# A change to a kernel

A Trainium2 kernel in raw Bass. Each change is traced through the code before it is run; then its result is given, and at the end why.

## The inputs

From the reference program:

~~~python
kernel_name = 'mk_perceiver_d1_seqx_r4_e1e522'
~~~

The reference program's inputs, by name, type and shape:

~~~text
x: float32 [64, 64, 256]
ctx_768: float32 [64, 256, 192]
L0_xattn_Wv: float32 [128, 256]
L0_xattn_bv: float32 [128]
L0_xattn_Wt: float32 [128, 192]
L0_xattn_bt: float32 [128]
L0_attn_wq: float32 [256, 256]
L0_attn_bq: float32 [256]
L0_attn_wk: float32 [256, 256]
L0_attn_bk: float32 [256]
L0_attn_wv: float32 [256, 256]
L0_attn_bv: float32 [256]
L0_attn_wo: float32 [256, 256]
L0_attn_bo: float32 [256]
L0_ffn_router_w: float32 [256, 14]
L0_ffn_w1: float32 [14, 256, 512]
L0_ffn_b1: float32 [14, 512]
L0_ffn_w2: float32 [14, 512, 256]
L0_ffn_b2: float32 [14, 256]
~~~

## The kernel

This version passes the check below. Parts that the changes do not touch are left out, as marked.

~~~python
from contextlib import ExitStack
import numpy as np
import concourse.bass as bass
from concourse import mybir
F32 = mybir.dt.float32
BF16 = mybir.dt.bfloat16
U32 = mybir.dt.uint32
I32 = mybir.dt.int32
ALU = mybir.AluOpType
ACT = mybir.ActivationFunctionType
AX = mybir.AxisListType
P = 128
B, S, D = 64, 64, 256
SC, DC, H = 256, 192, 128
NH, HD = 16, 16
E, F = 14, 512
NTOK = B * S
NT = NTOK // P
CB = DC - P
NB = NT // 2
# ... lines 21 to 23 left out
HC = P // HD
NPAIR = NH // 2
RG = P // 2
HG = RG // HD
VW = 2 * (HD + 1)
W2N = 16
W2C = E * FC * D // W2N
NSLOT = NTOK // P + E - 1
EVEN = -(-(NTOK // P + E // 2) // 4) * 4
REGION = NTOK + P
PAD0 = 8
REC = 264
R_RSTD, R_MEAN, R_VAR, R_PROB, R_TOK = D, D + 1, D + 2, D + 3, D + 4
NOWHERE = 1 << 20
# ... lines 38 to 43 stand in the diff
TURN = 4
GROUP = 4
DX = D + E
HEADT = 24
HEAD = -(-(HEADT * P - E * (P - 1)) // P)
LOOSE = 7
RECS = 8
LOG_SCALE = 2.0 ** -10
def need(engine, semaphore, value, most=None):
    if isinstance(value, int):
        if value <= 0:
            return
        if most is not None:
            value = min(value, most)
    engine.wait_ge(semaphore, value)
def run_steps(engine, step, first, last, lo=LO, hi=HI, turn=TURN):
    for i in range(first, lo):
        step(i, i % turn)
    with engine.Fori(0, (hi - lo) // turn) as n:
        for k in range(turn):
            step(n * turn + (lo + k), (lo + k) % turn)
    for i in range(hi, last):
        step(i, i % turn)
def live(t):
    return not isinstance(t, int) or 0 <= t < NT
def paired(t):
    return not isinstance(t, int) or 0 <= t < NB
# ... lines 71 to 78 left out
def arrivals(t, slot, ring, each):
    if isinstance(t, int):
        return each * (t // ring + 1)
    return (t - slot) * (each // ring) + each
# ... lines 83 to 86 left out
def build(nc, x, xT, ctxT, wvT, wtT, xb, wqT, wkT, avT, woT, bq, bk, bv, bo, boc, woN, routerT, w1, w2, b1T, b2, out):
    routed = nc.dram_tensor("routed", ((E + 1) * REGION, REC), F32).ap()
    deviations = nc.dram_tensor("deviations", (NB, P, 2), F32).ap()
    ctx = ExitStack()
    with ctx:
        def sb(name, shape, dtype=F32):
            return ctx.enter_context(nc.sbuf_tensor(name, shape, dtype))
        def sem(name):
            return ctx.enter_context(nc.semaphore(name))
# ... lines 96 to 105 left out
        def rows(t):
            return tok[:, bass.ds(t * D, D)]
# ... lines 108 to 145 left out
        std_b = arena[:, 2048:2048 + 4 * P].rearrange("p (s j) -> p s j", s=2)
        wvc_s = arena[:, 2048 + 4 * P:2048 + 4 * P + KC * H].rearrange("p (c h) -> p c h", c=KC)
        pair_rstd, pair_rvar, pair_std = (arena[:, 3072 + n * NT:3072 + (n + 1) * NT] for n in range(3))
# ... lines 149 to 153 left out
        vd = arena[:, 8192:8192 + 4 * NPAIR * VW].rearrange("p (s b n j) -> p s b n j", s=2, b=2, n=NPAIR)
# ... lines 155 to 162 left out
        pair_mv = sb("pair_mv", [P, 2, 2, 2])
        pair_vareps = sb("pair_vareps", [P, 2, 2])
        open_rstd = sb("open_rstd", [P, 2, 2])
        vnorm = sb("vnorm", [P, 2, 2])
        xn = sb("xn", [P, 2, D])
        xnT = sb("xnT", [P, 2, D])
        stats = sb("stats", [P, 2, 6])
        mv = sb("mv", [P, 2, 2, 2])
        mean = sb("mean", [P, NT])
        vareps = sb("vareps", [P, NT])
        rstd = sb("rstd", [P, NT])
# ... lines 174 to 180 stand in the diff
        smax = sb("smax", [P, NH])
        rsum = sb("rsum", [P, NH])
        o_n = sb("o_n", [P, D])
        ov = sb("ov", [P, D])
        dot = sb("dot", [P, NH])
        coef = sb("coef", [P, NH])
        along = sb("along", [P, D])
        o_f = sb("o_f", [P, 2, D])
        oT = sb("oT", [P, 2, D])
        stats3 = sb("stats3", [P, 6])
# ... lines 191 to 227 left out
        psum = ctx.enter_context(nc.psum_tensor("psum", [P, 8 * 512], F32))
        def bank(n, width=512):
            return psum[:, n * 512:n * 512 + width]
        fold = bank(1)[:, 400:400 + 4 * E].rearrange("p (n e) -> p n e", e=E)
        def turn_bank(t):
            return bank(5 if isinstance(t, int) and t < 2 else 1, D)
        def hid_bank(p):
            return bank(4 * (1 - p))
        def t_bank(p, b):
            return bank(4 + 2 * p + b)
# ... lines 238 to 244 stand in the diff
        y_out = [sem(f"y_out{n}") for n in range(4)]
        names = """
            first_made
            mask_made wv_in wt_in xb_in ctx_head_in consts_in zeroed consts_made vd_ones w2_in b2_in pads_out
            a_stats_raw a_stats a_vareps a_rstd a_std std_out a_xn a_xT_psum a_xT t_psum t_sbuf v_psum v_sbuf vsq_ok vnorm_unit
            vnorm_psum vnorm_sbuf dots_psum norms_kept norms_log norms_inv cos_sbuf tok_sum
            stats_raw stats_ok vareps_ok rstd_ok xn_ok xT_psum xT_ok qk_psum k_ok q_ok
            val_psum val_ok vv_ok vvsum_raw rvv_raw rvv_ok vd_ok kd_ok s_psum smax_ok centred exp_ok pT_psum pT_ok
            o_psum rsum_ok on_ok ov_ok dot_ok coef_ok along_ok of_ok oT_psum oT_ok wo_psum x3_ok
            bo_added stats3_raw stats3_ok vareps3_ok rstd3_ok std_ok l1_ok logit_ok
# ... lines 255 to 260 left out
        s = {n: sem(n) for n in names}
        block = ctx.enter_context(nc.Block())
        @block.sync
        def _(sp):
            rest = [(wq_s[:, :, :], wqT), (wk_s[:, :, :], wkT), (av_s[:, :, 0:D], avT), (wo_s[:, :, 0:D], woT),
                    (rt_s[:, :, :], routerT), (bq_s[:, :], bq), (bk_s[:, :], bk), (b1_s[:, :], b1T),
                    (woN_s[:, :, :], woN), (boc_s[:, :], boc),
                    (bv_s[:, :], bv.broadcast_to([P, D])), (bo_s[:, :], bo.broadcast_to([P, D]))]
            def load_x(i, k):
                need(sp, x_in[k], arrivals(i - 4, k, 4, 16))
                sp.dma_start(tok[:, bass.ds(i * 2 * D, 2 * D)].rearrange("p (j d) -> p j d", j=2),
                             x[bass.ds(i * 2 * P, 2 * P), :].rearrange("(j p) d -> p j d", j=2)).then_inc(x_in[k], 16)
            def load_tokens(i, k):
                if isinstance(i, int) and i == 6:
                    for to, source in rest:
                        sp.dma_start(to, source).then_inc(s["consts_in"], 16)
                if isinstance(i, int) and i == 0:
                    load_x(0, 0)
                    sp.dma_start(ctx_in_sb[:, 0, 0:2 * SC], ctxT[0, :, 0:2 * SC]).then_inc(s["ctx_head_in"], 16)
                    load_x(1, 1)
                    sp.dma_start(ctx_in_sb[:, 0, 2 * SC:CW], ctxT[0, :, 2 * SC:CW]).then_inc(ctx_in[0], 16)
                else:
                    need(sp, s["t_psum"], i - 3)
                    if not isinstance(i, int) or i >= TURNED:
                        sp.dma_start(xT_s[:, k], xT[bass.ds(i, 1)].rearrange("o p j -> (o p) j")).then_inc(ctx_in[k], 16)
                    sp.dma_start(ctx_in_sb[:, k], ctxT[bass.ds(i, 1)].rearrange("o p j -> (o p) j"))\
# ... lines 287 to 293 stand in the diff
            sp.wait_ge(s["zeroed"], ZEROED)
            def attention_moves(i, k):
                p = k % 2
                if isinstance(i, int) and i == LO - 1:
                    sp.wait_ge(s["cos_sbuf"], NB)
                if live(i):
                    need(sp, s["s_psum"], i - 1)
                if isinstance(i, int) and i >= LO + W2N:
                    sp.wait_ge(s["x3_ok"], E)
                    for e in range(2 * (i - LO - W2N), min(2 * (i - LO - W2N) + 2, E)):
                        sp.dma_start(b2_s[:, e * D:(e + 1) * D], b2[e:e + 1, :].broadcast_to([P, D]))\
                            .then_inc(s["b2_in"], 16)
# ... lines 306 to 317 stand in the diff
                    for r in range(RING):
                        sp.wait_ge(rec_out[r], arrivals(NT - RING + r, r, RING, 16))
                e = sp.value_load(expert_tab[0:1, bass.ds(i, 1)], min_val=0, max_val=E - 1)
                at = sp.value_load(base_tab[0:1, bass.ds(i, 1)], min_val=0, max_val=E * REGION)
                def load_record():
                    need(sp, s["g_y"], i - RECS + 1)
                    need(sp, s["g_token"], i - RECS + 1)
                    sp.dma_start(slot_rec[:, k, :], routed[bass.ds(at, P), :]).then_inc(rec_in[k], 16)
                def load_w1():
                    need(sp, s["g_hT_psum"], i - 3)
                    sp.dma_start(w1_s[:, k % 4, :], w1[bass.ds(e, 1)].rearrange("o p j -> (o p) j"))\
# ... lines 329 to 335 left out
                if isinstance(i, int) and i == part[1] - 1:
                    for t in range(i - 3, i + 1):
                        sp.wait_ge(y_out[t % 4], arrivals(t, t % 4, 4, 16))
            run_steps(sp, attention_moves, 0, NT - 1, LO, LO + W2N)
            sp.wait_ge(s["head_ok"], 2)
            sp.wait_ge(s["pads_out"], 16)
            for r in range(RING):
                sp.wait_ge(rec_out[r], arrivals(HEADT - RING + r, r, RING, 16))
            load_slot(0, 0, (0, EVEN))
            attention_moves(NT - 1, (NT - 1) % TURN)
            run_slots(sp, load_slot, 0, 0, used_tab, 1)
        @block.gpsimd
        def _(pool):
# ... lines 349 to 353 left out
            for tile, value in ((pair_rstd, LOG_SCALE ** 0.5), (pair_rvar, LOG_SCALE)):
                pool.memset(tile[:, 0:2 * TURNED], value).then_inc(s["vnorm_unit"], 1)
            def later_consts(i):
                if 4 <= i < 6:
                    half = 2 * NPAIR * VW
# ... lines 359 to 367 left out
                elif i == 2:
                    pool.memset(head_of[:, :, :], 1.0).then_inc(s["mask_made"], 1)
                    pool.wait_ge(s["mask_made"], 1)
                    pool.affine_select(out=head_of[:, :, :], in_=head_of[:, :, :], compare_op=ALU.is_gt, fill=0.0, base=1,
                                       pattern=[[-HD, HG], [-RG, 2]], channel_multiplier=1).then_inc(s["mask_made"], 1)
                    pool.wait_ge(s["mask_made"], 2)
                    pool.affine_select(out=head_of[:, :, :], in_=head_of[:, :, :], compare_op=ALU.is_gt, fill=0.0, base=HD,
                                       pattern=[[HD, HG], [RG, 2]], channel_multiplier=-1).then_inc(s["mask_made"], 1)
# ... lines 376 to 386 left out
            def context_step(j, k):
                p, q = k % 2, k % 2
                def deviation(n, p):
                    pair = bass.ds(n * 2, 2)
                    need(pool, s["a_stats"], n + 1)
                    need(pool, s["a_rstd"], n - 1)
                    need(pool, s["a_std"], n - TURNED - 1)
                    pool.tensor_scalar(pair_vareps[:, p], pair_mv[:, p, :, 1], LN_EPS, 1.0 / LOG_SCALE, ALU.add, ALU.mult)\
                        .then_inc(s["a_vareps"], 1)
                    need(pool, s["a_vareps"], n + 1)
                    pool.tensor_tensor(pair_rstd[:, pair], pair_vareps[:, p], mhalf[:, :].broadcast_to([P, 2]), ALU.pow)\
                        .then_inc(s["a_rstd"], 1)
                    need(pool, s["a_rstd"], n + 1)
                    pool.tensor_tensor(pair_rvar[:, pair], pair_rstd[:, pair], pair_rstd[:, pair], ALU.mult)
                    pool.tensor_tensor(pair_std[:, pair], pair_vareps[:, p], pair_rstd[:, pair], ALU.mult)\
                        .then_inc(s["a_std"], 1)
                n = j + TURNED
                if isinstance(j, int) and 0 <= n < TURNED:
                    need(pool, s["a_stats"], n + 1)
                    pool.tensor_tensor(pair_vareps[:, p], pair_mv[:, p, :, 1], eps[:, :].broadcast_to([P, 2]), ALU.add)\
                        .then_inc(s["a_vareps"], 1)
                    need(pool, s["a_vareps"], n + 1)
# ... lines 409 to 416 stand in the diff
                    need(pool, s["stats_ok"], b + 1)
                    pool.tensor_tensor(vareps[:, pair], mv[:, 1 - p, :, 1], eps[:, :].broadcast_to([P, 2]), ALU.add)\
                        .then_inc(s["vareps_ok"], 1)
                    pool.tensor_copy(mean[:, pair], mv[:, 1 - p, :, 0])
                    need(pool, s["vareps_ok"], b + 1)
                    pool.tensor_tensor(rstd[:, pair], vareps[:, pair], mhalf[:, :].broadcast_to([P, 2]), ALU.pow)\
                        .then_inc(s["rstd_ok"], 1)
                    need(pool, s["rstd_ok"], b + 1)
                    pool.tensor_tensor(std[:, pair], vareps[:, pair], rstd[:, pair], ALU.mult).then_inc(s["std_ok"], 1)
                if paired(j):
# ... lines 427 to 432 stand in the diff
                y, w, x = i - 3, i - 4, i - 9
                sent = [x] if live(x) else []
                if isinstance(i, int) and i >= HEADT + 5:
                    sent = [x for x in (2 * i - 38, 2 * i - 37) if x < HEADT]
                def settled(x, r):
                    grouped = x + GROUP - r % GROUP
                    need(pool, s["pos_ok"], grouped)
                    need(pool, s["prob_ok"], grouped)
                    need(pool, s["token_ok"], grouped)
                    need(pool, s["rstd3_ok"], grouped)
                def send(x, r):
                    if isinstance(x, int):
                        settled(x, r)
                    pool.indirect_dma_start(out=routed, out_offset=bass.IndirectOffsetOnAxis(ap=pos[:, r, :], axis=0),
# ... lines 447 to 449 left out
                if live(y):
                    need(pool, s["on_ok"], y + 1)
                    pool.tensor_tensor(ov[:, :], o_n[:, :], v_s[:, (k - 3) % 4, :], ALU.mult).then_inc(s["ov_ok"], 1)
                if live(y):
                    need(pool, s["coef_ok"], y + 1)
                    v_y = v_s[:, (k - 3) % 4, :].rearrange("p (h d) -> p h d", h=NH)
                    pool.tensor_tensor(along[:, :].rearrange("p (h d) -> p h d", h=NH), v_y,
                                       coef[:, :].unsqueeze(2).broadcast_to([P, NH, HD]), ALU.mult)\
                        .then_inc(s["along_ok"], 1)
                if live(w) and k % GROUP == GROUP - 1:
                    r = slice((k - 7) % RING, (k - 7) % RING + GROUP)
                    need(pool, s["stats3_ok"], w + 1)
                    pool.tensor_tensor(vareps3[:, :], rec[:, r, R_VAR], eps[:, :].broadcast_to([P, GROUP]), ALU.add)\
                        .then_inc(s["vareps3_ok"], GROUP)
                    pool.tensor_copy(rec[:, r, R_TOK].bitcast(U32), token_ids[:, bass.ds(w - 3, GROUP)])\
                        .then_inc(s["token_ok"], GROUP)
                    need(pool, s["vareps3_ok"], w + 1)
                    pool.tensor_tensor(rec[:, r, R_RSTD], vareps3[:, :], mhalf[:, :].broadcast_to([P, GROUP]), ALU.pow)\
                        .then_inc(s["rstd3_ok"], GROUP)
                if live(i):
                    need(pool, s["xn_ok"], i + 1)
# ... lines 471 to 473 left out
                if live(i):
                    need(pool, s["val_ok"], i + 1)
                    need(pool, s["vvsum_raw"], i)
                    pool.tensor_tensor(vv[:, :], v_s[:, k % 4, :], v_s[:, k % 4, :], ALU.mult).then_inc(s["vv_ok"], 1)
                return send
            run_steps(pool, context_step, -4, NB - 1, 6, 10)
# ... lines 480 to 482 left out
            context_step(NB - 1, NB - 1)
            attention_step(1, 1)
            context_step(NB, NB)
            run_steps(pool, attention_step, 2, NT + 2, RLO, RHI, RING)
            def expert_step(i, k, part):
# ... lines 488 to 491 left out
                if within(t, part):
                    need(pool, rec_in[n], arrivals(t, n, RECS, 16))
                    if not isinstance(t, int) or t >= 4:
                        need(pool, y_out[r], arrivals(t - 4, r, 4, 16))
# ... lines 496 to 499 left out
                if isinstance(i, int) and i == HEAD:
                    for n in range(HEAD - 3, HEAD):
                        pool.wait_ge(y_out[n % 4], arrivals(n, n % 4, 4, 16))
                pool.indirect_dma_start(
                    out=out, out_offset=bass.IndirectOffsetOnAxis(ap=token_of[:, q, :], axis=0),
# ... lines 505 to 523 left out
        def _(dve):
            dve.wait_ge(s["first_made"], 5)
            def ones_of_values():
                dve.wait_ge(s["zeroed"], ZEROED)
                for q in range(2):
                    for b in range(2):
                        dve.memset(vd[0:S, q, b, :, HD:HD + 1], 1.0).then_inc(s["vd_ones"], 1)
                        dve.memset(vd[S:P, q, b, :, VW - 1:VW], 1.0).then_inc(s["vd_ones"], 1)
                dve.memset(ends[:, :, :], 0.0).then_inc(s["vd_ones"], 1)
            def context_step(j, k):
# ... lines 534 to 536 left out
                def normalise():
                    need(dve, s["a_rstd"], t + 1)
                    need(dve, s["a_xT_psum"], t - 1)
                    for h in range(2):
                        made = dve.tensor_scalar(pair_xn[:, p, h * D:(h + 1) * D], rows(t * 2 + h), pair_mv[:, p, h, 0:1],
                                                 open_rstd[:, p, h:h + 1], ALU.subtract, ALU.mult)
                    made.then_inc(s["a_xn"], 1)
                def raw_statistics(n, r, p):
                    need(dve, x_in[r], arrivals(n, r, 4, 16))
                    need(dve, s["a_vareps"], n - 1)
                    for h in range(2):
                        raw = dve.bn_stats(pair_stats[:, p, h], rows(n * 2 + h))
                    raw.then_inc(s["a_stats_raw"], 1)
                def statistics(n, p):
                    need(dve, s["a_stats_raw"], n + 1)
                    for h in range(2):
                        whole = dve.bn_aggr(pair_mv[:, p, h, :], pair_stats[:, p, h])
                    whole.then_inc(s["a_stats"], 1)
                opening = isinstance(j, int) and j < 0
                if opening:
                    if paired(t):
                        normalise()
                    raw_statistics(j + TURNED, k, q)
                    statistics(j + TURNED, q)
                if isinstance(j, int) and j == 0:
                    normalise()
                if isinstance(j, int) and j == -3:
                    dve.wait_ge(s["csum_psum"], 1)
                    dve.scalar_tensor_tensor(wvc_s[:, :, :], bank(2, H).unsqueeze(1).broadcast_to([P, KC, H]), -1.0 / D,
                                             wv_s[:, :, :], ALU.mult, ALU.add).then_inc(s["centre_ok"], 1)
                if paired(v) and not (isinstance(v, int) and v < TURNED):
                    need(dve, s["v_psum"], v + 1)
                    need(dve, s["dots_psum"], v - 1)
                    need(dve, std_in[p], arrivals(v - TURNED, p, 2, 16))
                    if isinstance(v, int) and v == TURNED:
                        dve.wait_ge(s["first_made"], 6)
                    dve.scalar_tensor_tensor(vT[:, p, :].rearrange("f (h t) -> f h t", h=2),
                                             std_b[:, p, :].rearrange("f (t h) -> f h t", h=2), xbs_s[:, :],
                                             bank(p, 2 * P).rearrange("f (h t) -> f h t", h=2), ALU.mult, ALU.add)\
                        .then_inc(s["v_sbuf"], 1)
                def norm_of_v(j, q, column):
                    need(dve, s["vnorm_psum"], j + 1)
                    need(dve, s["norms_kept"], j - 1)
                    dve.tensor_tensor(vnorm[:, q, :], bank(column)[:, 2 * P:2 * P + 2], pair_rvar[:, bass.ds(j * 2, 2)],
                                      ALU.mult).then_inc(s["vnorm_sbuf"], 1)
                if paired(j) and not (isinstance(j, int) and j < TURNED):
                    need(dve, s["a_std"], j - TURNED + 1)
                    norm_of_v(j, q, q)
                if paired(b):
# ... lines 586 to 592 left out
                        whole = dve.bn_aggr(mv[:, p, h, :], stats[:, h, :])
                    whole.then_inc(s["stats_ok"], 1)
                if paired(j):
                    need(dve, s["dots_psum"], j + 1)
                    need(dve, s["norms_log"], j - 1)
                    need(dve, s["vnorm_sbuf"], j + 1)
                    for h in range(2):
                        kept = dve.tensor_scalar(norm[:, q, h * SC:(h + 1) * SC], bank(2)[:, h * SC:(h + 1) * SC],
                                                 vnorm[:, q, h:h + 1], LOG_SCALE * COS_EPS ** 2, ALU.mult, ALU.max)
                    kept.then_inc(s["norms_kept"], 1)
                if paired(v) and isinstance(v, int) and v < TURNED:
# ... lines 604 to 612 stand in the diff
                    dve.scalar_tensor_tensor(av_s[:, :, D:DX], fold[:, 0:1, :].broadcast_to([P, KC, E]), -1.0 / D,
                                             rt_s[:, :, :], ALU.mult, ALU.add).then_inc(s["centre_ok"], 1)
                    dve.wait_ge(s["centre_ok"], 2)
                    dve.tensor_tensor(bor_s[:, :, :], av_s[:, :, D:DX],
                                      boc_s[:, :].unsqueeze(2).broadcast_to([P, KC, E]), ALU.mult).then_inc(s["bor_ok"], 1)
                if isinstance(v, int) and v == NB - 2:
                    dve.wait_ge(s["fold_psum"], 1)
                    dve.tensor_copy(wo_s[:, :, D:DX], fold[:, 1:1 + KC, :]).then_inc(s["fold_ok"], 1)
                    dve.tensor_copy(lbias[:, :], fold[:, 3, :]).then_inc(s["fold_ok"], 1)
                    dve.wait_ge(s["fold_ok"], 2)
                if paired(j):
                    need(dve, s["norms_inv"], j + 1)
                    need(dve, s["tok_sum"], j - 1)
                    for h in range(2):
                        c = slice(h * SC, (h + 1) * SC)
                        made = dve.scalar_tensor_tensor(cos[:, q, c], rnorm[:, q, c], pair_rstd[:, bass.ds(j * 2 + h, 1)],
                                                        bank(3)[:, c], ALU.mult, ALU.mult)
                    made.then_inc(s["cos_sbuf"], 1)
                if isinstance(j, int) and j == NB - 4:
                    ones_of_values()
            def attention_step(i, k, parts=("tile", "ranked", "lcs", "routes", "probs"), aside=()):
# ... lines 634 to 645 left out
                o_ps = bank(7, NH * (HD + 1)).rearrange("p (h d) -> p h d", h=NH)
                rank_ps = bank(7)[:, 400:400 + GROUP * E].rearrange("p (t e) -> p t e", t=GROUP)
                def each(column):
                    return column.unsqueeze(2).broadcast_to([P, GROUP, E])
                experts = iota_e[:, :].unsqueeze(1).broadcast_to([P, GROUP, E])
                if live(y):
                    need(dve, s["o_psum"], y + 1)
                    dve.reciprocal(rsum[:, :], o_ps[:, :, HD]).then_inc(s["rsum_ok"], 1)
                if "counts" in aside:
                    aside["counts"]()
                if live(w):
                    need(dve, s["wo_psum"], w + 1)
                    need(dve, s["bo_added"], w + 1)
                    if not isinstance(w, int) or w >= RING:
                        need(dve, rec_out[r], arrivals(w - RING, r, RING, 16))
# ... lines 661 to 664 left out
                if live(y):
                    need(dve, s["rsum_ok"], y + 1)
                    dve.tensor_tensor(o_n[:, :].rearrange("p (h d) -> p h d", h=NH), o_ps[:, :, 0:HD],
                                      rsum[:, :].unsqueeze(2).broadcast_to([P, NH, HD]), ALU.mult)\
                        .then_inc(s["on_ok"], 1)
                if live(w):
                    need(dve, s["x3_ok"], w + 1)
                    dve.bn_stats(stats3[:, :], rec[:, r, 0:D]).then_inc(s["stats3_raw"], 1)
                if gather:
                    need(dve, s["logit_ok"], w + 1)
                    dve.tensor_reduce(lmax[:, :], logit[:, :, :], AX.X, ALU.max).then_inc(s["lmax_ok"], GROUP)
                if live(w):
                    need(dve, s["stats3_raw"], w + 1)
                def normalise(t, p):
                    if isinstance(t, int):
                        need(dve, s["std_ok"], t // 2 + 1 if t < RLO else NB)
# ... lines 681 to 688 stand in the diff
                    need(dve, s["rstd3_ok"], of_last)
                    need(dve, s["expl_ok"], of_last - GROUP)
                    dve.tensor_tensor(lcs[:, :, :], lc[:, :, :], each(rec[:, done, R_RSTD]), ALU.mult)\
                        .then_inc(s["lcs_ok"], GROUP)
                if ranks:
                    need(dve, s["rank_psum"], of_last)
                    dve.tensor_tensor(ranked[:, :, :], rank_ps, onehot[:, :, :], ALU.mult)\
                        .then_inc(s["ranked_ok"], GROUP)
                if gather:
                    need(dve, s["lmax_ok"], of_group)
                    dve.tensor_tensor(lc[:, :, :], logit[:, :, :], each(lmax[:, :]), ALU.subtract)\
# ... lines 700 to 740 left out
                if live(i):
                    need(dve, s["val_psum"], i + 1)
                    need(dve, s["along_ok"], i - 3)
                    dve.tensor_tensor(v_s[:, k % 4, :], bank(6, D), bv_s[:, :], ALU.add).then_inc(s["val_ok"], 1)
# ... lines 745 to 757 left out
                if live(i):
                    dve.scalar_tensor_tensor(l1[:, k % GROUP, :], bank(6)[:, D:DX], std[:, bass.ds(i, 1)], lbias[:, :],
# ... lines 760 to 763 left out
                s_ps = psum[:, 0:NH * S].rearrange("p (h j) -> p h j", h=NH)
# ... lines 765 to 775 left out
                if live(u):
                    need(dve, s["smax_ok"], u + 1)
                    need(dve, s["pT_psum"], u - 1)
                    if isinstance(u, int) and u == 0:
                        dve.wait_ge(s["tok_sum"], NB)
                    dve.tensor_tensor(prob[:, (k - 1) % 2, :].rearrange("p (h j) -> p h j", h=NH), s_ps,
                                      smax[:, :].unsqueeze(2).broadcast_to([P, NH, S]), ALU.subtract)\
                        .then_inc(s["centred"], 1)
            run_steps(dve, context_step, -4, NB - 3, 6, 10)
            attention_step(-1, 3)
            context_step(NB - 3, NB - 3)
            context_step(NB - 2, NB - 2)
            dve.wait_ge(s["consts_made"], CONSTS)
            attention_step(0, 0)
            context_step(NB - 1, NB - 1)
            attention_step(1, 1)
            context_step(NB, NB)
# ... lines 793 to 810 left out
            def head_plan():
# ... lines 812 to 822 left out
                plan(dve.tensor_tensor(passed_head[:, :, :],
                                       ends[0:1, at, PAD0:].unsqueeze(1).broadcast_to([1, HEAD, E]),
                                       slot_row[0:1, :].unsqueeze(2).broadcast_to([1, HEAD, E]), ALU.is_lt))
                settle()
            def head_tables():
                plan(dve.tensor_reduce(expert_head[:, :], passed_head[:, :, :], AX.X, ALU.add))
                plan(dve.tensor_tensor(risen_head[:, :, :], passed_head[:, :, :],
                                       growth[0:1, :].unsqueeze(1).broadcast_to([1, HEAD, E]), ALU.mult))
# ... lines 831 to 876 left out
            def normalise_slot(t, r):
                need(dve, rec_in[r], arrivals(t, r, RECS, 16))
# ... lines 879 to 881 left out
            def finish_slot(u, r):
                p, q = r % 2, r % 4
                e = dve.value_load(expert_tab[0:1, bass.ds(u, 1)], min_val=0, max_val=E - 1)
                need(dve, s["g_y_psum"], u + 1)
                dve.tensor_tensor(ysum[:, p, :], bank(2 + p, D), b2_s[:, bass.ds(e * D, D)], ALU.add)\
                    .then_inc(s["g_ysum"], 1)
                need(dve, s["g_ysum"], u + 1)
                if not isinstance(u, int) or u >= 4:
                    need(dve, y_out[q], arrivals(u - 4, q, 4, 16))
# ... lines 891 to 936 left out
        def _(act):
            act.dma_start(wt_s[:, :, :], wtT).then_inc(s["wt_in"], 16)
            act.dma_start(wv_s[:, :, :], wvT).then_inc(s["wv_in"], 16)
            act.dma_start(xb_s[:, :], xb).then_inc(s["xb_in"], 16)
            act.preload_act_table_set("natural_log_exp_and_others")
            act.wait_ge(s["xb_in"], 16)
            act.wait_ge(s["first_made"], 5)
            act.activation(xbs_s[:, :], xbv_s, ACT.Copy, scale=LOG_SCALE ** 0.5).then_inc(s["first_made"], 1)
            def context_step(i, k):
                t, p, n, q, w = i, k % 2, i + 1, (k + 1) % 2, i - 2
                if paired(w):
                    need(act, s["norms_kept"], w + 1)
                    need(act, s["cos_sbuf"], w - 1)
# ... lines 950 to 967 stand in the diff
                        need(act, s["v_psum"], t + 1)
                        need(act, s["dots_psum"], t - 1)
                        act.activation(vT[:, p, :], bank(1, 2 * P), ACT.Identity, bias=xbv_s).then_inc(s["v_sbuf"], 1)
                        act.activation(vsq[:, p, :], bank(1, 2 * P), ACT.Square, bias=xbv_s).then_inc(s["vsq_ok"], 1)
                    else:
                        need(act, s["v_sbuf"], t + 1)
                        act.activation(vsq[:, p, :], vT[:, p, :], ACT.Square).then_inc(s["vsq_ok"], 1)
                if paired(n) and isinstance(n, int) and n < TURNED:
                    need(act, s["a_xT_psum"], n + 1)
                    need(act, s["v_psum"], n - 1)
                    act.activation(pair_xnT[:, q, :], bank(0), ACT.Copy).then_inc(s["a_xT"], 1)
                if isinstance(n, int) and n == NB:
                    attention_step(-1, 3)
                if paired(t):
# ... lines 982 to 985 left out
            def copy_probabilities(v, p):
                need(act, s["pT_psum"], v + 1)
                need(act, s["o_psum"], v - 1)
                act.activation(probT[:, p, :], psum[:, 1024:2048], ACT.Copy).then_inc(s["pT_ok"], 1)
            def route_exponents(z):
                need(act, s["lcs_ok"], z + 1)
                need(act, s["lsum_ok"], z - 3)
                act.activation(expl[:, :, :], lcs[:, :, :], ACT.Exp).then_inc(s["expl_ok"], GROUP)
            def copy_output(y, q):
                need(act, s["oT_psum"], y + 1)
                need(act, s["wo_psum"], y - 1)
                act.activation(oT[:, q, :], bank(5, D), ACT.Copy).then_inc(s["oT_ok"], 1)
            def exponentiate(u, q):
# ... lines 999 to 1011 stand in the diff
                p, t, u, v, y, z = k % 2, i + 1, i - 1, i - 2, i - 3, i - 5
                if live(i):
                    need(act, s["qk_psum"], i + 1)
                    for c in range(KC):
                        last = act.activation(kT[:, p, c * P:(c + 1) * P], bank(4)[:, c * P:(c + 1) * P],
                                              ACT.Identity, bias=bk_s[:, c:c + 1])
                    last.then_inc(s["k_ok"], 1)
                if live(v):
                    copy_probabilities(v, p)
                if live(z) and k % GROUP == 0:
# ... lines 1022 to 1030 left out
                def spread_keys(places):
                    for g in places:
                        last = act.activation(kd[:, p, :, :, g * S:(g + 1) * S],
                                              kT[:, p, :].rearrange("p (c b j) -> p c b j", c=KC, b=2), ACT.Copy,
# ... lines 1035 to 1039 left out
                if live(t):
                    need(act, s["xT_psum"], t + 1)
                    need(act, s["val_psum"], t - 1)
                    act.activation(xnT[:, 1 - p, :], bank(5, D), ACT.Copy).then_inc(s["xT_ok"], 1)
# ... lines 1044 to 1049 left out
            run_steps(act, context_step, -1, NB, 4, 12)
            context_step(NB, NB)
# ... lines 1052 to 1055 left out
            context_step(NB + 1, NB + 1)
            run_steps(act, attention_step, 1, NT, RLO)
            def copy_slot(t, q):
                need(act, s["g_xT_psum"], t + 1)
                need(act, s["g_hT_psum"], t - 1)
                act.activation(xgT[:, q, :], turn_bank(t), ACT.Copy).then_inc(s["g_xT"], 1)
            def gelu_slot(i, p, e):
                need(act, s["g_hT_psum"], i + 1)
                need(act, s["g_y_psum"], i - 1)
                for f in range(FC):
                    last = act.activation(hidT[:, p, f * P:(f + 1) * P], hid_bank(p)[:, f * P:(f + 1) * P], ACT.Gelu,
                                          bias=b1_s[:, bass.ds(e * FC + f, 1)])
                last.then_inc(s["g_hT"], 1)
            def expert_of(i):
                return act.value_load(expert_tab[0:1, bass.ds(i, 1)], min_val=0, max_val=E - 1)
# ... lines 1071 to 1110 left out
        def _(pe):
# ... lines 1112 to 1118 left out
            def turn(tile, source, signal):
                for c in range(KC):
                    mm = pe.transpose(tile[:, c * P:(c + 1) * P], source[:, c * P:(c + 1) * P], ident[:, :])
                mm.then_inc(signal, 1)
            def context_step(i, k):
# ... lines 1124 to 1130 left out
                if paired(t):
# ... lines 1132 to 1143 left out
                    raw = not (isinstance(t, int) and t < TURNED)
                    if raw:
                        need(pe, s["vnorm_sbuf"], t - 1)
                        if isinstance(t, int) and t == TURNED:
                            pe.wait_ge(s["a_xT"], TURNED)
# ... lines 1149 to 1151 left out
                    need(pe, s["v_sbuf"], t)
                    if isinstance(t, int) and t == NB - 2:
                        pe.wait_ge(s["bor_ok"], 1)
                    if isinstance(t, int) and t == NB - 1:
# ... lines 1156 to 1164 left out
                if isinstance(n, int) and 0 <= n < TURNED:
# ... lines 1166 to 1172 left out
                if paired(u) and not (isinstance(u, int) and u < TURNED):
                    norm_of_v(u, q, q)
                if isinstance(n, int) and n == NB:
                    pe.wait_ge(s["t_sbuf"], NB - 1)
                    attention_step(-1, 3)
                if paired(t):
# ... lines 1179 to 1182 left out
                if paired(u):
# ... lines 1184 to 1187 left out
                    for b in range(2):
                        h = slice(b * S, (b + 1) * S)
                        pe.matmul(bank(2)[h, :], ones[:, h], tsq[:, q, b * 2 * SC:(b + 1) * 2 * SC], start=True, stop=True)
                    for j in range(2):
                        for b in range(2):
                            h = slice(b * S, (b + 1) * S)
                            mm = pe.matmul(bank(3)[h, j * SC:(j + 1) * SC], vT[:, q, j * P + b * S:j * P + (b + 1) * S],
                                           tT[:, q, (2 * b + j) * SC:(2 * b + j + 1) * SC], start=True, stop=True)
                    mm.then_inc(s["dots_psum"], 1)
                if paired(t) and isinstance(t, int) and t < TURNED:
                    norm_of_v(t, p, 1)
                if isinstance(t, int) and t == NB - 3:
                    pe.wait_ge(s["consts_in"], 16 * RESTS)
                    pe.wait_ge(s["v_sbuf"], t + 1)
# ... lines 1202 to 1204 left out
                if isinstance(t, int) and t == NB - 2:
# ... lines 1206 to 1213 left out
            def turn_probabilities(v, p):
                need(pe, s["exp_ok"], v + 1)
                need(pe, s["pT_ok"], v)
                for n in range(NPAIR):
                    mm = pe.transpose(psum[:, 1024 + n * P:1024 + (n + 1) * P], prob[:, p, n * P:(n + 1) * P],
                                      ident[:, :])
                mm.then_inc(s["pT_psum"], 1)
            def turn_output(y, q):
                need(pe, s["of_ok"], y + 1)
                turn(bank(5), o_f[:, q, :], s["oT_psum"])
            def rank_group(last):
# ... lines 1225 to 1229 left out
                pe.matmul(rank_ps, ones16[:, :], earlier[:, :].unsqueeze(1).broadcast_to([P, GROUP, E]),
# ... lines 1231 to 1238 left out
            def weigh_values(v, p):
                need(pe, s["pT_ok"], v + 1)
                need(pe, s["vd_ok"], v + 1)
                need(pe, s["on_ok"], v)
                for n in range(NPAIR):
                    for b in range(2):
                        h = slice(b * S, (b + 1) * S)
                        mm = pe.matmul(bank(7)[h, n * VW:(n + 1) * VW], probT[:, p, n * P + b * S:n * P + (b + 1) * S],
                                       vd[:, p, b, n, :], start=True, stop=True)
# ... lines 1248 to 1255 left out
            def attention_step(i, k):
                p, t, u, v, y, w = k % 2, i + 1, i - 1, i - 2, i - 3, i - 4
                def scores(c):
                    q = (k - 1) % 2
                    for b in range(2):
                        h = slice(b * S, (b + 1) * S)
                        for g in range(2):
                            r = slice(g * RG, (g + 1) * RG)
                            mm = pe.matmul(bank(g)[h, c * HG * S:(c + 1) * HG * S],
                                           qT[r, q, c * P + b * S:c * P + (b + 1) * S], kd[r, q, c, b, :],
# ... lines 1266 to 1277 left out
                if isinstance(i, int) and i == NT:
                    before_scores()
                    all_scores()
                    return
                if live(i):
                    need(pe, s["xT_ok"], i + 1)
                    need(pe, s["q_ok"], i)
                    for m, weight in enumerate((wk_s, wq_s)):
                        for c in range(KC):
                            at = (m * KC + c) * P
                            for d in range(KC):
# ... lines 1289 to 1296 stand in the diff
                    need(pe, s["logit_ok"], i - 3)
                    if isinstance(i, int) and i == 0:
                        pe.wait_ge(s["t_sbuf"], NB)
                    for d in range(KC):
# ... lines 1301 to 1306 stand in the diff
                    turn_output(y, (k - 3) % 2)
                if live(w) and k % GROUP == GROUP - 1:
                    need(pe, s["on_ok"], v)
                    rank_group(w)
                if isinstance(i, int) and i == HEADT + 4:
                    need(pe, s["on_ok"], v)
                    count_experts(HEADT, s["head_psum"])
                if live(v):
# ... lines 1315 to 1321 stand in the diff
                    turn(bank(5), xn[:, 1 - p, :], s["xT_psum"])
                if live(y):
                    need(pe, s["l1_ok"], i + 1, NT)
                    project(y, (k - 3) % 2)
            run_steps(pe, context_step, -1, NB, 8, 12)
            pe.wait_ge(s["consts_made"], CONSTS)
            attention_step(0, 0)
            context_step(NB, NB)
            pe.wait_ge(s["vnorm_sbuf"], NB)
            attention_step(1, 1)
            pe.wait_ge(s["cos_sbuf"], NB)
            run_steps(pe, attention_step, 2, NT + 1)
            def expert_of(u):
                return pe.value_load(expert_tab[0:1, bass.ds(u, 1)], min_val=0, max_val=E - 1)
            def first_layer(i, r):
# ... lines 1337 to 1339 left out
                need(pe, w1_in[r], arrivals(i, r, 4, 16))
# ... lines 1341 to 1345 left out
            def turn_slot(t, q):
                need(pe, s["g_xg"], t + 1)
                need(pe, s["g_xT"], t)
                turn(turn_bank(t), xg[:, q, :], s["g_xT_psum"])
            def second_layer(u, q, e):
                need(pe, s["g_hT"], u + 1)
                need(pe, s["g_ysum"], u - 1)
                for f in range(FC):
                    mm = pe.matmul(bank(2 + q, D), hidT[:, q, f * P:(f + 1) * P],
                                   w2_s[:, bass.ds(e * (FC * D) + f * D, D)], start=f == 0, stop=f == FC - 1)
                mm.then_inc(s["g_y_psum"], 1)
            pe.wait_ge(s["xT_ok"], NT)
            pe.wait_ge(s["oT_ok"], NT - 3)
            turn_slot(0, 0)
            turn_probabilities(NT - 2, 0)
# ... lines 1361 to 1370 left out
            turn_probabilities(NT - 1, 1)
# ... lines 1372 to 1426 left out
def in_order(a):
    n = a.reshape(KC, 2, HG, HD, -1).transpose(1, 0, 2, 3, 4)
    return np.ascontiguousarray(n.reshape(a.shape))
def lay_out(x, ctx_768, L0_xattn_Wv, L0_xattn_bv, L0_xattn_Wt, L0_xattn_bt, L0_attn_wq, L0_attn_bq, L0_attn_wk,
# ... lines 1431 to 1434 left out
    ctx = ctx_768.reshape(NB, 2, 2, SC, DC)
    wt = L0_xattn_Wt.T
    return {
        "x": np.ascontiguousarray(x.reshape(NTOK, D)),
        "xT": np.ascontiguousarray(x.reshape(NB, 2 * P, KC, P).transpose(0, 3, 2, 1).reshape(NB, P, KC * 2 * P)),
        "ctxT": np.concatenate([ctx[..., :P].transpose(0, 4, 2, 1, 3).reshape(NB, P, 4 * SC),
                                ctx[..., P:].transpose(0, 2, 4, 1, 3).reshape(NB, P, 2 * SC)], axis=2),
# ... lines 1442 to 1460 left out
def kernel(**inputs):
# ... lines 1462 to 1469 left out
    return result.results[0]["out"].reshape(B, S, D)
~~~

## The check

Each version is built for the chip and then run in the instruction-level simulator with its race detector on. The run must end, and the outputs must be finite and agree with the reference within bounds. A version can fail by a data race, a semaphore race, a deadlock, NaN or inf, wrong values, a read of memory that it has not written, or a refusal by the build. The simulator fills memory that was never written with NaN and refuses most reads of bytes that still belong to an earlier tile. The race detector takes semaphore waits and drains, with what follows from them, as order. Queue order serves between TensorE's matmuls and transposes, except in the row-tile case below; on another engine it does not order a compute instruction's write after an earlier compute instruction's read, whatever the distance. It also counts as data races, when nothing orders them, two engines on one PSUM bank and 32-partition quadrant, reads included; two matmuls from different row tiles of one tiling mode into one bank and quadrant; and two Pool instructions in which different Q7 cores both read or both write the same 16 partitions, the cores being counted from each operand's start partition. A wait on an engine's compute instruction covers its earlier compute instructions. Most reads of SBUF or PSUM bytes last written under another tensor's name are refused, padding included.

## Change 1, to the kernel above

~~~diff
--- before.py
+++ after.py
@@ -38,6 +38,7 @@
 LN_EPS, ATT_EPS, COS_EPS = 1e-5, 1e-8, 1e-8
 ZEROED, CONSTS = 4, 12
 TURNED = 4
+AHEAD = 5
 LO, HI = 8, 28
 RING, RLO, RHI = 8, 12, 28
 RESTS = 12
@@ -174,7 +175,6 @@
         qT = sb("qT", [P, 2, KC * P])
         kT = sb("kT", [P, 2, KC * P])
         v_s = sb("v_s", [P, 4, D])
-        v_swap = sb("v_swap", [P, 2, D])
         vv = sb("vv", [P, D])
         vvsum = sb("vvsum", [P, NH])
         rvv = sb("rvv", [P, 4, NH])
@@ -238,7 +238,6 @@
         x_in = [sem(f"x_in{n}") for n in range(4)]
         ctx_in = [sem(f"ctx_in{n}") for n in range(4)]
         std_in = [sem(f"std_in{n}") for n in range(2)]
-        swap_in = [sem(f"swap_in{n}") for n in range(2)]
         rec_out = [sem(f"rec_out{n}") for n in range(RING)]
         rec_in = [sem(f"rec_in{n}") for n in range(RECS)]
         w1_in = [sem(f"w1_in{n}") for n in range(4)]
@@ -287,7 +286,21 @@
                         .then_inc(ctx_in[k], 16)
                 if paired(i + 2):
                     load_x(i + 2, (k + 2) % 4)
+                def turned(n):
+                    return isinstance(n, int) and not TURNED <= n < NB
+                if not turned(i - 1):
+                    spread_deviations(i - 1, (k - 1) % 2)
+                if not turned(i):
+                    need(sp, s["a_std"], i - TURNED + 1)
+                    sp.dma_start(deviations[bass.ds(i, 1)].rearrange("o p h -> (o p) h"), pair_std[:, bass.ds(i * 2, 2)])\
+                        .then_inc(s["std_out"], 16)
+            def spread_deviations(n, q):
+                need(sp, s["std_out"], arrivals(n - TURNED, 0, 1, 16))
+                need(sp, s["v_sbuf"], n - 1)
+                sp.dma_start(std_b[:, q, :], deviations[bass.ds(n, 1)].rearrange("o p h -> o (p h)").broadcast_to([P, 2 * P]))\
+                    .then_inc(std_in[q], 16)
             run_steps(sp, load_tokens, 0, NB, 8, 12)
+            spread_deviations(NB - 1, (NB - 1) % 2)
             sp.wait_ge(s["consts_made"], CONSTS)
             sp.dma_start(routed.rearrange("(e r) c -> r e c", r=REGION)[0:P],
                          pad_rec[:, :].unsqueeze(1).broadcast_to([P, E + 1, REC])).then_inc(s["pads_out"], 16)
@@ -306,12 +319,6 @@
                 if not isinstance(i, int):
                     sp.dma_start(w2_s[:, bass.ds((i - LO) * W2C, W2C)],
                                  w2[bass.ds(i - LO, 1)].rearrange("o p j -> (o p) j")).then_inc(s["w2_in"], 16)
-                if live(i):
-                    need(sp, s["val_ok"], i + 1)
-                    need(sp, s["vd_ok"], i - 1)
-                    for b in range(2):
-                        sp.dma_start(v_swap[(1 - b) * S:(2 - b) * S, p, :], v_s[b * S:(b + 1) * S, k, :])\
-                            .then_inc(swap_in[p], 16)
             def load_slot(i, k, part):
                 if isinstance(i, int) and i == HEAD:
                     sp.wait_ge(s["plan_ok"], 3)
@@ -409,8 +416,6 @@
                     need(pool, s["a_xn"], n - 1)
                     pool.tensor_tensor(open_rstd[:, p], pair_vareps[:, p], mhalf[:, :].broadcast_to([P, 2]), ALU.pow)\
                         .then_inc(s["a_rstd"], 1)
-                if paired(n) and not (isinstance(j, int) and j < 0):
-                    deviation(n, p)
                 b = j - 1
                 if paired(b):
                     pair = bass.ds(b * 2, 2)
@@ -427,6 +432,10 @@
                     need(pool, s["cos_sbuf"], j + 1)
                     both = tok[:, bass.ds(j * 2 * D, 2 * D)]
                     pool.tensor_tensor(both, both, cos[:, q, :], ALU.add).then_inc(s["tok_sum"], 1)
+                if isinstance(j, int) and j == 0:
+                    deviation(TURNED, 0)
+                if paired(j + AHEAD) and not (isinstance(j, int) and j < 0):
+                    deviation(j + AHEAD, 1 - p)
                 if isinstance(j, int) and -2 <= j < 6:
                     later_consts(j + 2)
             def attention_step(i, k):
@@ -604,9 +613,12 @@
                     if v == 0:
                         dve.wait_ge(s["vnorm_unit"], 2)
                     norm_of_v(v, p, 1)
-                if paired(j + TURNED) and not opening:
-                    raw_statistics(j + TURNED, k, q)
-                    statistics(j + TURNED, q)
+                if isinstance(j, int) and j == 0:
+                    raw_statistics(TURNED, 0, 0)
+                    statistics(TURNED, 0)
+                if paired(j + AHEAD) and not opening:
+                    raw_statistics(j + AHEAD, (k + AHEAD) % 4, p)
+                    statistics(j + AHEAD, p)
                 if isinstance(v, int) and v == NB - 3:
                     dve.wait_ge(s["consts_in"], 16 * RESTS)
                     dve.wait_ge(s["csum_psum"], 2)
@@ -681,8 +693,10 @@
                     need(dve, s["xT_psum"], t - 1)
                     dve.tensor_scalar(xn[:, p, :], rows(t), mean[:, bass.ds(t, 1)], rstd[:, bass.ds(t, 1)],
                                       ALU.subtract, ALU.mult).then_inc(s["xn_ok"], 1)
-                if live(t) and not (isinstance(t, int) and t == 1):
+                if live(t) and not (isinstance(t, int) and t in (1, 2)):
                     normalise(t, (k + 1) % 2)
+                if isinstance(i, int) and i == 0:
+                    normalise(2, 0)
                 if isinstance(i, int) and i == -1:
                     normalise(1, 1)
                 if scales:
@@ -950,18 +964,6 @@
                     act.activation(rnorm[:, p, :], norm[:, p, :], ACT.Ln).then_inc(s["norms_log"], 1)
                     need(act, s["norms_log"], w + 1)
                     act.activation(rnorm[:, p, :], rnorm[:, p, :], ACT.Exp, scale=-0.5).then_inc(s["norms_inv"], 1)
-                def turned(x):
-                    return isinstance(x, int) and x < TURNED
-                if paired(n) and not turned(n):
-                    need(act, s["std_out"], arrivals(n - TURNED, 0, 1, 16))
-                    need(act, s["v_sbuf"], n - 1)
-                    act.dma_start(std_b[:, q, :],
-                                  deviations[bass.ds(n, 1)].rearrange("o p h -> o (p h)").broadcast_to([P, 2 * P]))\
-                        .then_inc(std_in[q], 16)
-                if paired(i + 2) and not turned(i + 2):
-                    need(act, s["a_std"], i + 2 - TURNED + 1)
-                    act.dma_start(deviations[bass.ds(i + 2, 1)].rearrange("o p h -> (o p) h"),
-                                  pair_std[:, bass.ds(i * 2 + 4, 2)]).then_inc(s["std_out"], 16)
                 if paired(t):
                     need(act, s["vnorm_psum"], t - 1)
                     if isinstance(t, int) and t < TURNED:
@@ -999,13 +1001,13 @@
                 need(act, s["centred"], u + 1)
                 act.activation(prob[:, q, :], prob[:, q, :], ACT.Exp, scale=HD ** -0.5).then_inc(s["exp_ok"], 1)
             def spread_values(u, q, r):
-                need(act, swap_in[q], arrivals(u, q, 2, 32))
+                need(act, s["val_ok"], u + 1)
                 need(act, s["o_psum"], u - 1)
                 def heads(tile, odd):
                     return tile.rearrange("p (n o d) -> p n o d", n=NPAIR, o=2)[:, :, odd]
                 act.activation(vd[0:S, q, 0, :, 0:HD], heads(v_s[0:S, r, :], 0), ACT.Copy)
-                act.activation(vd[S:P, q, 0, :, HD + 1:VW - 1], heads(v_swap[S:P, q, :], 1), ACT.Copy)
-                act.activation(vd[0:S, q, 1, :, 0:HD], heads(v_swap[0:S, q, :], 0), ACT.Copy)
+                act.activation(vd[S:P, q, 0, :, HD + 1:VW - 1], heads(v_s[0:S, r, :], 1), ACT.Copy)
+                act.activation(vd[0:S, q, 1, :, 0:HD], heads(v_s[S:P, r, :], 0), ACT.Copy)
                 act.activation(vd[S:P, q, 1, :, HD + 1:VW - 1], heads(v_s[S:P, r, :], 1), ACT.Copy)\
                     .then_inc(s["vd_ok"], 1)
             def attention_step(i, k):
@@ -1289,8 +1291,9 @@
                                 mm = pe.matmul(bank(4)[:, at:at + P], weight[:, d, c * P:(c + 1) * P],
                                                xnT[:, p, d * P:(d + 1) * P], start=d == 0, stop=d == KC - 1)
                     mm.then_inc(s["qk_psum"], 1)
+                ramp = isinstance(i, int) and i < 3
                 before_scores()
-                if live(v):
+                if live(v) and not ramp:
                     turn_probabilities(v, p)
                 if live(i):
                     need(pe, s["l1_ok"], i)
@@ -1301,6 +1304,12 @@
                         mm = pe.matmul(bank(6, DX), xnT[:, p, d * P:(d + 1) * P], av_s[:, d, :], start=d == 0,
                                        stop=d == KC - 1)
                     mm.then_inc(s["val_psum"], 1)
+                if ramp:
+                    need(pe, s["xn_ok"], t + 1)
+                    need(pe, s["xT_ok"], t)
+                    turn(bank(5), xn[:, 1 - p, :], s["xT_psum"])
+                if live(v) and ramp:
+                    turn_probabilities(v, p)
                 all_scores()
                 if live(y):
                     need(pe, s["xT_ok"], i + 1, NT)
@@ -1315,7 +1324,7 @@
                     if k % GROUP == 0:
                         need(pe, s["ranked_ok"], i - 4)
                     weigh_values(v, p)
-                if live(t):
+                if live(t) and not ramp:
                     need(pe, s["xn_ok"], t + 1)
                     need(pe, s["xT_ok"], t)
                     need(pe, s["oT_ok"], y + 1)
~~~

### Trace

1. The hunks, in order.
 - Constant `AHEAD = 5`.
 - `v_swap` and `swap_in` go.
 - SP `load_tokens` gains `spread_deviations(i - 1)` and the `deviations` store, with one more spread after the loop (`std_out`, `std_in`, `std_b`, `pair_std`).
 - SP `attention_moves` loses the swap DMAs and the waits on `val_ok` and `vd_ok`.
 - Pool: `deviation` moves behind `tok_sum` and runs 5 ahead, with `deviation(TURNED, 0)` at j = 0.
 - DVE: raw statistics run 5 ahead, with both 4 and 5 at j = 0.
 - DVE: `normalise(2, 0)` moves to attention step 0.
 - ACT loses the deviation DMAs.
 - ACT `spread_values` reads `v_s` directly, behind `val_ok`.
 - PE: for i < 3 the turn into bank 5 precedes the scores, and `turn_probabilities` follows it.

2. SP indices. NT = 32 and NB = 16. At i = 0..3 `turned(i)` is true, so nothing is sent. At i = 4 `turned(3)` suppresses the spread, and the store of pair 4 waits `a_std` >= 1. At i = 5, spread 4 waits `std_out` >= 16 before store 5 is issued. In the loop (8..11) `arrivals(n - TURNED, 0, 1, 16)` gives 16(n-4)+16; for n = 7 that is 64, after stores 4 to 7. At i = 15, spread 14 waits 176; the trailing spread 15 waits 192. Only one store is ever in flight on `std_out`, so no wait is met by another store's partial increments. `(k - 1) % 2` is the parity of i-1.

3. Can `std_b` be overwritten early? Spread n waits `v_sbuf` >= n-1, which means pair n-2, the former user of that slot, has been read. That reader itself waited on `std_in[p]`, so increments for one slot do not overlap. `std_in` and `std_out` now have SP as their only issuer.

4. Does SP's blocking close a cycle? At step i it has already issued context i and x i+2 before it waits `a_std` >= i-3. That value comes from Pool's `deviation(i)` at j = i-5, behind `cos_sbuf` of pair i-5. Spread i-1 waits for V of pair i-3, whose own std was spread at SP step i-2. DVE's j = i-5 reads x pair i, loaded at step i-2. At the start, DVE j = 0 reads x 4 and x 5, loaded at steps 2 and 3, where `t_psum` need is at most 0. Pool j = 0 then makes `a_std` 1 for SP step 4. The order runs forward. The definitions of `t` and `v` in DVE's `context_step` are left out, but v ahead of j by one or two fits either way.

5. Statistics slots. `raw_statistics(5)` at j = 0 waits `a_vareps` >= 4, so `vareps` of pair 3 has read `pair_mv` slot 1, and the aggregate of pair 3 had read `pair_stats` slot 1. DVE's own `normalise()` at j = 0 also reads slot 1 (pair 3) and queue order does not protect it. Is `statistics(5)` a write after an unordered read? Between them stands `need(dve, s["a_stats_raw"], n + 1)`, at 6, on a DVE instruction issued after the normalise; a wait on it covers the earlier ones. Closed. At j = 1, raw 6 waits `a_vareps` 5, given by Pool's j = 0. For a middle trip j = 7, raw 12 waits 11, from `deviation(10)` at Pool j = 5. `(k + AHEAD) % 4` is 12 % 4 = 0. Parity: Pool's j+5 has `1 - p`; DVE's `p` is paired with `q` as the opposite parity, as the `normalise`/`norm_of_v` uses show. The last is j = 10, pair 15.

6. Pool's scratch. `deviation(5)` writes `pair_vareps` slot 1 after `a_rstd` >= 4, so the opening pow of pair 3 is done. For n >= 6, `a_std` >= n-5 covers the `pair_std` multiplication of pair n-2. DVE's `norm_of_v(j)` waits `a_std` j-3, made five Pool steps earlier. Nothing is left unordered here.

7. `spread_values`. The old DMA put `v_s[0:S]` in `v_swap[S:P]` and the reverse. The new `vd[S:P, q, 0]` reads `v_s[0:S]` odd heads, and `vd[0:S, q, 1]` reads `v_s[S:P]` even heads: the same values. Is an ACT operand from partitions 0..63 to 64..127 legal? Both have 64 partitions starting on quadrants; the Trainium skill's SBUF page takes an operand's partitions from its own start and dim 0, and its Vector page judges inputs and output by separate start quadrants. No stated rule ties output to input start on ACT, so a small doubt stays.

8. Lifetime of `v_s`. DVE writes tile i after `need(dve, s["along_ok"], i - 3)`, that is tile i-4's along. That follows `on_ok`, hence `o_psum`, hence `vd_ok` of tile i-4, whose signal is on the last of the four ACT reads. Closed. What of the order that the swap wait carried? SP had waited `zeroed` and `consts_made` before it; DVE waits both (`ones_of_values` at j = 12, and before attention 0) ahead of any `val_ok`. So the cleared `vd` and its ones are ordered.

9. SP without `val_ok` and `vd_ok`. The `w2_s` loads begin at i = 8 behind `cos_sbuf` NB and `s_psum` 7. Pool's last read of `cos` is covered if `s_psum` implies `centred` 0, behind `tok_sum` NB; the scores' wait lies in left-out lines. After step 31 the slot loads lose `val_ok` 32, and the placement of `w1_s` and `slot_rec` is also left out. No printed line shows an overlap.

10. DVE `normalise(2, 0)` at i = 0 waits `std_ok` 2 and `xT_psum` 1; tile 0 has then left `xn` slot 0. `xn_ok` still counts 0, 1, 2, 3 in order. `xT_psum` 1 comes from PE's step -1, which precedes anything DVE step 0 needs from PE step 0.

11. PE ramp. At i = 0, turn 1 needs `xn_ok` 2 (DVE step -1) and `xT_ok` 1. At i = 1, turn 2 needs `xn_ok` 3 (DVE step 0) and `xT_ok` 2 (ACT step 0). At i = 2, turn 3 needs `xn_ok` 4: DVE step 2 reaches `normalise(3)` before its `val_psum` wait, needing only `xT_psum` 2; DVE step 1 needs scores 0 from PE step 1, which are past. ACT's `copy_probabilities(0)` at step 2 waits for `pT_psum` 1, now behind turn 3, but turn 3 needs only `xT_ok` 3 from ACT step 1. No cycle.

12. Bank 5. `xT_ok` t means ACT copied the previous tile out. The dropped `oT_ok` wait was y+1 <= 0 for i < 3. Context tiles `t_bank` end in banks 4 to 7, and `t_sbuf` NB is waited at i = 0 before the V projection, ahead of the turn. The slots of `xnT` are guarded by `val_psum` t-1 on ACT.

13. Weighing. No printed fault survives. The riskiest new access is ACT's direct read of `v_s` across partition halves, closed in time by `val_ok` and the `along_ok` chain. The residue is the cross-half operand and the waits lost on SP whose memory placement is left out. The forecast is a pass.

Verdict before the run: it passes the check (chance of passing: 83 in 100).

### Result

The version passed the check. It also gave the right result on a Trainium2 chip.

## Why change 1 passed

A near version failed with a semaphore race:

~~~text
SemaphoreRace: SP (I-80) waits for semaphore $152 std_out >= 16, which can be met by SP (I-71) (incremented it to 16) and also by SP (I-78) (incremented it to 32): on hardware the wait may pass after either.
~~~

From that version to this one:

~~~diff
--- before.py
+++ after.py
@@ -289,10 +289,10 @@
                 def turned(n):
                     return isinstance(n, int) and not TURNED <= n < NB
+                if not turned(i - 1):
+                    spread_deviations(i - 1, (k - 1) % 2)
                 if not turned(i):
                     need(sp, s["a_std"], i - TURNED + 1)
                     sp.dma_start(deviations[bass.ds(i, 1)].rearrange("o p h -> (o p) h"), pair_std[:, bass.ds(i * 2, 2)])\
                         .then_inc(s["std_out"], 16)
-                if not turned(i - 1):
-                    spread_deviations(i - 1, (k - 1) % 2)
             def spread_deviations(n, q):
                 need(sp, s["std_out"], arrivals(n - TURNED, 0, 1, 16))
~~~

The easiest break is the shared counter `std_out`. SP now issues both the store of pair i and the spread of pair i-1, and `spread_deviations` waits `arrivals(n - TURNED, 0, 1, 16)`: 16 for pair 4, 32 for pair 5, up to 192 for pair 15. In the passing order `spread_deviations(i - 1, (k - 1) % 2)` precedes the store. At i = 5 the wait for 16 is met by the store of pair 4 alone, because pair 5's store stands behind that wait. Every later step repeats this, so one store is in flight at a time.

The near version issues pair 5's store first. Then `std_out >= 16` can be met by either store; the message shows 16 after I-71 and 32 after I-78, likely the stores of pairs 4 and 5. Pair 4's bytes could still be missing from `deviations` when the spread reads them; that loss on a chip was not run.

The deciding rule is the message's, and the Trainium skill's DMA page gives the mechanism: engines finish independently, so two DMAs in flight on one semaphore can fill each other's count.

The direct `v_s` reads hold through `val_ok`, and their reuse through `along_ok`, `on_ok`, `o_psum` and `vd_ok`.

The trace in hindsight. The forecast was right. Step 2 decided it: "Only one store is ever in flight on `std_out`", with the waits 16, 64, 176 and 192 recounted and correct. It met exactly the hazard that the near version shows. One count in step 6 is loose: `deviation(TURNED, 0)` runs at j = 0, so for pair 4 `a_std` is made four Pool steps before `norm_of_v`, not five, and the order still holds. The doubt in step 7 about ACT reading one partition half and writing the other is settled by the accepted build and the right result on the chip. Steps 4, 5 and 9 leaned in part on left-out lines: the definitions of `t` and `v`, the slot parity, and the scores' wait with the placement of `w1_s` and `slot_rec`. The pass shows that none of these failed in this version.

To carry over. When DMA stores and the waits on their shared counting semaphore move onto one queue, check that the wait for store n is issued before store n+1, or that store n+1 is ordered after the increments of store n that the wait counts, so that no later store's increments can meet it early.
